# A change to a kernel

A Trainium2 kernel in raw Bass. Each change is traced through the code before it is run; then its result is given, and at the end why.

## The inputs

From the reference program:

~~~python
kernel_name = 'mk_xattn_seq_d1_seqx_r4_860e7f'
~~~

The reference program's inputs, by name, type and shape:

~~~text
x: float32 [8, 256, 320]
ctx_2048: float32 [8, 120, 512]
fside_Bx4x4_0: float32 [8, 4, 4]
L0_xattn_w_q: float32 [320, 320]
L0_xattn_w_k: float32 [512, 320]
L0_xattn_w_v: float32 [512, 320]
L0_xattn_w_k_ip: float32 [512, 320]
L0_xattn_w_v_ip: float32 [512, 320]
L0_xattn_w_out: float32 [320, 320]
L0_xattn_b_out: float32 [320]
~~~

## The kernel

This version passes the check below. Parts that the changes do not touch are left out, as marked.

~~~python
from contextlib import ExitStack
import concourse.bass as bass
from concourse import mybir
F32 = mybir.dt.float32
F32R = mybir.dt.float32r
ALU = mybir.AluOpType
ACT = mybir.ActivationFunctionType
X = mybir.AxisListType.X
P = 128
B, S, D, C = 8, 256, 320, 512
H, DH = 20, 16
TEXT, IP = 112, 8
KEYS = TEXT + IP
BOX = IP // 2
GRID = 16
PAIRS = H // 2
QT = S // P
CC = C // P
XC = 3
DP = XC * P
GROUP = 4
GROUPS = H // GROUP
HPC = P // DH
SCALE = float(DH) ** -0.5
NEG = -10000.0 / SCALE
STACK = 3 * 32
# ... lines 27 to 36 left out
TW = DH + 2
# ... lines 38 to 57 left out
        for ab in range(2):
# ... lines 59 to 67 left out
def build(nc, xT, x, ctxT, ctx_ipT, bbox, wq, wk, wv, wk_ip, wv_ip, w_out, b_out, consts, out):
    ctx = ExitStack()
    with ctx:
        def sb(name, shape, dt=F32):
            return ctx.enter_context(nc.sbuf_tensor(name, shape, dt))
        def sem(name):
            return ctx.enter_context(nc.semaphore(name))
        k_dram = nc.dram_tensor("k_dram", (B, 2, 3, DH, 4, XC, KEYS), F32, kind="Internal").ap()
        q_dram = nc.dram_tensor("q_dram", (2, 2, 3, DH, 4, XC, S), F32, kind="Internal").ap()
# ... lines 77 to 81 left out
        ctx_raw = raw[:, 2 * CC * DP:].rearrange("p (j n) -> p j n", j=CC)
        probs = raw[0:TEXT, 0:PAIRS * 2 * S].rearrange("p (a n) -> p a n", a=PAIRS)
        vt_more = sb("vt", [P, B * VB])
        vt = vt_more[0:TEXT].rearrange("p (b n) -> p b n", b=B)
        wq_raw = vt_more[:, 0:XC * DP].rearrange("p (j n) -> p j n", j=XC)
        wv_raw = vt_more[:, XC * DP:XC * DP + CC * D].rearrange("p (j n) -> p j n", j=CC)
        ctx_hl = sb("ctx_hl", [P, 2, CC * B * TEXT], F32R)
        ctx_h, ctx_l = (ctx_hl[:, n].rearrange("p (j n) -> p j n", j=CC) for n in range(2))
        vr = ctx_hl[:, 0, 0:B * D].bitcast(F32).rearrange("p (b n) -> p b n", b=B)
        cip_raw = sb("cip_raw", [P, CC, P])
        cip_h, cip_l = (sb(n, [P, CC, P], F32R) for n in ("cip_h", "cip_l"))
        key_w = sb("key_w", [P, 4, CC * DP], F32R)
        wk_h, wk_l, wkip_h, wkip_l = (key_w[:, n].rearrange("p (j n) -> p j n", j=CC) for n in range(4))
        key_w_flat = key_w[:].rearrange("p s n -> p (s n)")
        wq_h, wq_l = (sb(n, [P, XC, DP], F32R) for n in ("wq_h", "wq_l"))
# ... lines 97 to 105 stand in the diff
        inside = sb("inside", [P, QT, B, BOX])
        some = sb("some", [P, QT, B])
        mask = sb("mask", [P, QT, B, IP])
        bias = sb("bias", [P, D])
        x_raw = sb("x_raw", [P, XC, S])
        x_h, x_l = (sb(n, [P, XC, S], F32R) for n in ("x_h", "x_l"))
        q_h, q_l = (sb(n, [P, XC, S], F32R) for n in ("q_h", "q_l"))
        qs = [sb("qs0", [P, PAIRS, S], F32R)[:],
              key_w_flat[:, 2 * CC * DP:2 * CC * DP + PAIRS * S].rearrange("p (a n) -> p a n", a=PAIRS)]
        ks = [sb("ks0", [P, 2, PAIRS, KEYS], F32R),
              key_w_flat[:, 0:2 * PAIRS * KEYS].rearrange("p (s a n) -> p s a n", a=PAIRS, s=2)]
        negmax = sb("negmax", [P, QT, 2, PAIRS])
        shift = sb("shift", [64, S], F32R)
        shift_h, shift_l = shift[0:H], shift[32:32 + H]
        ips = sb("ips", [P, QT, H, IP])
# ... lines 121 to 124 left out
        ipr = sb("ipr", [P, QT, H])
        ipp = sb("ipp", [P, QT, XC * HPC, IP])
        pip = sb("pip", [P, XC, S], F32R)
        vipn = sb("vipn", [B * IP, D])
        vm = sb("vm", [P, D])
        vip_h, vip_l = (sb(n, [P, D], F32R) for n in ("vip_h", "vip_l"))
        on_h, on_l = (ctx_hl[:, 1, n * XC * S:(n + 1) * XC * S].rearrange("p (c n) -> p c n", c=XC) for n in range(2))
        xb = sb("xb", [P, QT, D])
# ... lines 133 to 136 left out
        t_banks = psum("t_banks", 1024)
        t_bank = [t_banks[:, 0:512], t_banks[:, 512:1024]]
        t_both = t_banks[:].rearrange("p (t n) -> p t n", t=QT)
# ... lines 140 to 154 stand in the diff
        va_ready, va_done = sem("va_ready"), sem("va_done")
        a_ready, a_max, a_used = sem("a_ready"), sem("a_max"), sem("a_used")
        shift_ready, sh_done, sl_done, shift_in = (sem(n) for n in ("shift_ready", "sh_done", "sl_done", "shift_in"))
        ipm_done, ipd_done, ipe_done, ipz_done, ipr_done, ipp_done = (
            sem(n) for n in ("ipm_done", "ipd_done", "ipe_done", "ipz_done", "ipr_done", "ipp_done"))
        ipt_ready, pih_done, pil_done = sem("ipt_ready"), sem("pih_done"), sem("pil_done")
        vm_done, viph_done, vip_done = sem("vm_done"), sem("viph_done"), sem("vip_done")
        b_ready, p_done = sem("b_ready"), sem("p_done")
        t_ready, t_copied, tq_ready, rq_done, onq_done = (
            sem(n) for n in ("t_ready", "t_copied", "tq_ready", "rq_done", "onq_done"))
        o_ready, onh_done, onl_done = (sem(n) for n in ("o_ready", "onh_done", "onl_done"))
        out_ready, xb_done, y_done, y_stored = (sem(n) for n in ("out_ready", "xb_done", "y_done", "y_stored"))
# ... lines 167 to 180 left out
        wvip_h, wvip_l = (w[:, :, 0:D] for w in (wkip_h, wkip_l))
        wo_raw = ctx_raw[:, 0:XC, 0:D]
        WO_SPLIT = split_of(wo_in, 16, wo_h[:], wo_l[:], wo_raw)
        VIP_SPLIT = split_of(vip_w_in, 16, wvip_h, wvip_l, vip_w_raw)
        EARLY = 2 * XC
        pair_parts = (slice(0, EARLY), slice(EARLY, PAIRS))
# ... lines 187 to 191 left out
            return (t.rearrange("r a n -> r (a n)") if part == 0 else
                    t.rearrange("r (j m) n -> r j (m n)", m=2)).bitcast(F32)
        def exists(b):
# ... lines 195 to 200 stand in the diff
            for b in range(B):
                step(b, b % 2)
        block = ctx.enter_context(nc.Block())
        @block.sync
        def _(sp):
# ... lines 206 to 210 left out
            sp.dma_start(x_raw[:], xT[0]).then_inc(x_in, 16)
# ... lines 212 to 218 left out
            def load_x(c):
                sp.wait_ge(xl_done, c)
                sp.wait_ge(xh_done, c)
                sp.dma_start(x_raw[:], xT[c]).then_inc(x_in, 16)
            def keys(c, k, part):
                for ab in range(2):
                    rows = slice(3 * DH * ab, 3 * DH * (ab + 1))
                    sp.dma_start(pairs_of(ks[k][rows, ab], part),
                                 rows_of(k_dram[c, ab].rearrange("b d j m n -> (b d) j m n"), part)
                                 ).then_inc(ks_in[part], 16)
            def store_queries(c, k):
# ... lines 230 to 232 left out
                for done, tile, blocks in ((qh_done, q_h, slice(0, 3, 2)), (ql_done, q_l, slice(1, 2))):
                    sp.wait_ge(done, 2 * (c + 1))
                    for ab in range(2):
                        src = tile[64 * ab:64 * ab + 64].rearrange("p m n -> p (m n)").bitcast(F32)
                        dst = q_dram[k, ab, blocks].rearrange("b d j m n -> (d j) b (m n)")
                        sp.dma_start(dst, src.unsqueeze(1).to_broadcast(list(dst.shape))).then_inc(q_stored, 16)
            def queries(c, k, part):
# ... lines 240 to 253 stand in the diff
                    sp.dma_start(qs[k][r:r + 2, :, :].bitcast(F32), rows.bitcast(F32)).then_inc(shift_in, 16)
            def store(b):
                sp.wait_ge(y_done, QT * (b + 1))
                sp.dma_start(out[b].rearrange("(t p) d -> p t d", p=P), y[:]).then_inc(y_stored, 16)
            def residual(b):
# ... lines 259 to 270 stand in the diff
                    load_x(b + 4)
# ... lines 272 to 284 stand in the diff
                    sp.wait_ge(b_ready, PAIRS * (b + 1))
                    keys(b + 2, k, 1)
                    queries(b + 2, k, 1)
                if exists(b + 1):
                    shifts(b + 1, 1 - k)
# ... lines 290 to 296 left out
            store_queries(0, 0)
            load_x(2)
            for part in range(2):
# ... lines 300 to 309 stand in the diff
            sp.wait_ge(marked, 2)
            sp.dma_start(ks[1][STACK:STACK + SHIFT].rearrange("r s a n -> r (s a n)").bitcast(F32),
# ... lines 312 to 331 stand in the diff
                sp.dma_start(out[B - 1, t * P:(t + 1) * P], y[:, t]).then_inc(y_stored, 16)
            sp.wait_ge(y_stored, 16 * (B + 1))
        @block.tensor
        def _(pe):
            def three(out_ap, products, start=True, stop=True, **more):
                for n, (lhsT, rhs) in enumerate(products):
                    mm = pe.matmul(out_ap, lhsT, rhs, start=start and n == 0, stop=stop and n == len(products) - 1, **more)
                return mm
            def image_keys():
# ... lines 341 to 362 stand in the diff
                three(spare[1][:, 0:D],
                      [(t[:, j, :], w[:, j, :]) for j in range(CC)
                       for t, w in ((cip_h, wvip_h), (cip_h, wvip_l), (cip_l, wvip_h))]).then_inc(vipn_ready, 1)
            def project_q(c, chunks=range(XC)):
# ... lines 367 to 369 left out
                for m in chunks:
                    cols = slice(m * P, (m + 1) * P)
# ... lines 372 to 374 left out
                    mm = three(spare[m // 2][:, S * (m % 2):S * (m % 2) + S], prods)
                    if m:
                        mm.then_inc(q_ready, 1)
            def project_v(b):
                if b >= 4:
                    pe.wait_ge(va_done, b - 3)
                n = slice(b * TEXT, (b + 1) * TEXT)
                three(v_bank[b % 4][0:TEXT, 0:D],
                      [(t[:, j, n], w[:, j, :]) for j in range(CC)
                       for t, w in ((ctx_h, wv_h), (ctx_h, wv_l), (ctx_l, wv_h))]).then_inc(va_ready, 1)
            def a_free(c, n):
                if n >= 2:
                    pe.wait_ge(a_used, 2 * GROUPS * c + n - 1)
                elif n == 0 and c:
                    pe.wait_ge(sl_done, c)
            def score_a(c, k, n):
# ... lines 391 to 395 left out
                for p in range(2):
                    mm = pe.matmul(a_bank[n % 2][:, 2 * KEYS * p:2 * KEYS * (p + 1)].rearrange("p (s n) -> p s n", s=2),
# ... lines 398 to 400 left out
                mm.then_inc(a_ready, 1)
            def transpose_max(c):
                pe.wait_ge(a_max, 2 * GROUPS * (c + 1))
                pe.wait_ge(a_used, 2 * GROUPS * (c + 1))
                for t in range(QT):
                    mm = pe.transpose(a_bank[0][0:H, t * P:(t + 1) * P], negmax[:, t].rearrange("p a n -> p (a n)"), ident)
                mm.then_inc(shift_ready, 1)
# ... lines 408 to 413 left out
            def score_b(b, k, p):
                if p == 0:
                    pe.wait_ge(shift_in, 32 * (b + 1))
                b_free(b, p)
                banks = b_banks(b)
                for ab in range(2):
                    mm = pe.matmul(banks[p % len(banks)][0:TEXT, S * ab:S * ab + S],
                                   ks[k][0:STACK + SHIFT, ab, p, 0:TEXT],
                                   qs[k][0:STACK + SHIFT, p, :], start=True, stop=True)
                mm.then_inc(b_ready, 1)
            def transpose_ip(b, banks):
                pe.wait_ge(ipp_done, b + 1)
                for c in range(XC):
                    for t in range(QT):
                        at = S * (c % 2) + t * P
                        mm = pe.transpose(banks[c // 2][0:HPC * IP, at:at + P],
                                          ipp[:, t, HPC * c:HPC * (c + 1), :].rearrange("p h n -> p (h n)"), ident)
                    if c:
                        mm.then_inc(ipt_ready, 1)
            def text_out(b, part, at=None):
# ... lines 434 to 440 left out
                for g in range(2 * part, min(2 * part + 2, GROUPS)):
                    for j in range(GROUP):
                        h = GROUP * g + j
                        mm = pe.matmul(bk[32 * j:32 * j + 32, S * (g % 2):S * (g % 2) + S],
# ... lines 445 to 447 left out
                mm.then_inc(t_ready, 1)
# ... lines 449 to 451 left out
            def queries_first(b):
# ... lines 453 to 458 left out
                for g in range(GROUPS):
                    mm = rows_first(t_bank[0], w * g, 0, g)
                mm.then_inc(tq_ready, 1)
# ... lines 462 to 475 left out
            def outputs(b):
                image_ready(b)
                pe.wait_ge(onq_done, b + 1)
                for chunks in ((0, 1), (2,)):
                    for c in chunks:
                        for t in range(QT):
                            at = S * (c % 2) + t * P
                            heads_first(t_bank[c // 2][:, at:at + P], t, c, start=t == 0 and c != 1)
                    for c in chunks:
                        mm = image_out(t_bank[c // 2][:, S * (c % 2):S * (c % 2) + S], c)
                    mm.then_inc(o_ready, 1)
            def project_out(b, t, chunks=range(XC), each=False):
                q = slice(t * P, (t + 1) * P)
                for j in chunks:
# ... lines 490 to 495 left out
                    mm = three(spare[t][:, 0:D], [(o[:, j, q], w[:, j, :]) for o, w in prods],
                               start=j == 0, stop=j == XC - 1)
                if j == XC - 1:
                    mm.then_inc(out_ready, 1)
            def spare_free(b, t):
                if exists(b + 2):
                    pe.wait_ge(ql_done, 2 * (b + 2) + t + 1)
                else:
                    pe.wait_ge(y_done, QT * (b - 2) + t + 1)
            def step(b, k):
                c = b + 1
                if not exists(c):
                    last_step(b, k)
                    return
                def both(p):
                    b_free(b, p)
                    score_a(c, 1 - k, p)
                    score_b(b, k, p)
                def out_half(t):
                    if exists(b - 1):
                        spare_free(b, t)
# ... lines 517 to 530 stand in the diff
                both(4)
                both(5)
                text_out(b, 0)
# ... lines 534 to 543 left out
                if exists(b + 3):
                    if exists(b - 1):
                        pe.wait_ge(y_done, QT * b)
                    else:
                        pe.wait_ge(ql_done, 2 * (b + 3))
                    project_q(b + 3, [0])
                queries_first(b)
                if exists(b + 3):
# ... lines 552 to 561 stand in the diff
                score_b(b, k, 6)
                score_b(b, k, 7)
                text_out(b, 0)
                project_out(b - 1, 1)
                score_b(b, k, 8)
                score_b(b, k, 9)
# ... lines 568 to 570 left out
                def chunk_rows(n):
                    pe.wait_ge(t_copied, 3 * b + n + 1)
                    for t in range(QT):
                        for g in range(2 * n, min(2 * n + 2, GROUPS)):
                            at = 2 * w * t + w * (g % 2)
                            mm = rows_first(rows_at[n], at, t, g)
                    mm.then_inc(tq_ready, 1)
                def chunk_outputs(n):
# ... lines 579 to 581 left out
                    image_out(outs_at[n][:, 0:S], n).then_inc(o_ready, 1)
# ... lines 583 to 595 left out
                        project_out(b, t, [j], each=True)
            project_k(0)
            project_k(1)
# ... lines 599 to 622 stand in the diff
            project_q(2)
            project_v(7)
            every_step(pe, step)
        @block.scalar
        def _(act):
            copy = nc.scalar.copy
            nc.scalar.preload_act_table_set("natural_log_exp_and_others")
            def split(n):
                loaded, count, hi, _, raw = splits[n]
                act.wait_ge(loaded, count)
                copy(hi, raw).then_inc(high, 1)
            def split_x(c):
                act.wait_ge(x_in, 16 * (c + 1))
                if c:
                    act.wait_ge(q_ready, 2 * c)
                copy(x_h[:, 0:2, :], x_raw[:, 0:2, :])
                copy(x_h[64:P, 2, :], x_raw[64:P, 2, :]).then_inc(xh_done, 1)
            def high_q(c, part):
# ... lines 641 to 643 left out
                if part == 0:
                    copy(q_h[:, 0:2, :], spare[0].rearrange("p (m n) -> p m n", m=2)).then_inc(qh_done, 1)
                else:
                    copy(q_h[:, 2, :], spare[1][:, 0:S]).then_inc(qh_done, 1)
            def high_shift(c):
                act.wait_ge(shift_ready, c + 1)
# ... lines 650 to 655 stand in the diff
                    act.wait_ge(ipp_done, c)
                nc.scalar.activation(ipe[:], ipd[:], ACT.Exp, scale=SCALE).then_inc(ipe_done, 1)
            def probabilities(b, p):
                act.wait_ge(b_ready, PAIRS * b + p + 1)
                if p in (0, 4, 8) and b:
                    act.wait_ge(t_ready, 3 * (b - 1) + p // 4 + 1)
                nc.scalar.activation(probs[:, p, :], b_banks(b)[p % len(b_banks(b))][0:TEXT, :], ACT.Exp,
                                     scale=SCALE).then_inc(p_done, 1)
            def high_ip(b):
# ... lines 665 to 668 left out
                copy(pip[0:64, 0:2, :], banks[0][0:64, :].rearrange("p (m n) -> p m n", m=2)).then_inc(pih_done, 1)
                act.wait_ge(ipt_ready, 2 * b + 2)
                copy(pip[0:64, 2, :], banks[1][0:64, 0:S]).then_inc(pih_done, 1)
            def copy_text(b, part, at=None):
                act.wait_ge(t_ready, 3 * b + part + 1)
# ... lines 674 to 681 stand in the diff
                     src[:, 0:S * n].rearrange("p (g n) -> p g n", g=n)).then_inc(t_copied, 1)
            def high_out(b):
                act.wait_ge(o_ready, 2 * b + 1)
                if b:
                    act.wait_ge(out_ready, QT * b)
                copy(on_h[:, 0:2, :], t_bank[0].rearrange("p (c n) -> p c n", c=2)).then_inc(onh_done, 1)
                act.wait_ge(o_ready, 2 * b + 2)
                copy(on_l[0:64, 2, :], t_bank[1][0:64, 0:S]).then_inc(onh_done, 1)
            def step(b, k):
                c = b + 1
# ... lines 692 to 700 stand in the diff
                    probabilities(b, p)
                copy_text(b, 1)
                high_shift(c)
                copy_text(b, 2)
                high_ip(b)
                image_exp(c)
                if exists(b + 3):
                    high_q(b + 3, 0)
                    high_q(b + 3, 1)
# ... lines 710 to 718 stand in the diff
                copy_text(b, 0)
                probabilities(b, 8)
                probabilities(b, 9)
                copy_text(b, 1)
                copy_text(b, 2, at=b_bank[0])
                for n, at in enumerate((t_bank[0], t_bank[1], a_bank[0])):
# ... lines 725 to 727 left out
                    if n < 2:
                        copy(on_h[:, n, :], at[:, 0:S]).then_inc(onh_done, 1)
                    else:
                        copy(on_l[0:64, n, :], at[0:64, 0:S]).then_inc(onh_done, 1)
            def copy_v(b):
                act.wait_ge(va_ready, b + 1)
                copy(vt[:, b, 0:H * VW].rearrange("p (h d) -> p h d", h=H)[:, :, 0:DH],
                     v_bank[b % 4][0:TEXT, 0:D].rearrange("p (h d) -> p h d", h=H)).then_inc(va_done, 1)
            for n in range(KEY_SPLIT[1]):
                split(n)
            act.wait_ge(zeroed, 1)
            split_x(0)
            for n in range(KEY_SPLIT[1], V_SPLIT):
                split(n)
            high_q(0, 0)
            high_q(0, 1)
# ... lines 744 to 772 stand in the diff
        @block.vector
        def _(dve):
            sub = lambda o, a, b: nc.vector.tensor_tensor(o, a, b, ALU.subtract)
            def split(n):
                _, _, hi, lo, raw = splits[n]
                dve.wait_ge(high, n + 1)
                sub(lo, raw, hi).then_inc(low, 1)
            steps = 0
            def chained(ins):
                nonlocal steps
                steps += 1
                ins.then_inc(mask_step, 1)
                dve.wait_ge(mask_step, steps)
            def box_mask():
                dve.wait_ge(box_in, 16)
                for t in range(QT):
# ... lines 789 to 794 left out
                    chained(nc.vector.tensor_reduce(some[:, t], o, X, ALU.max))
                    nc.vector.tensor_scalar(mask[:, t, :, 0:BOX], some[:, t].unsqueeze(2).to_broadcast([P, B, BOX]),
                                            NEG, None, ALU.mult)
                    nc.vector.tensor_scalar(mask[:, t, :, BOX:IP], o, -NEG, NEG, ALU.mult, ALU.add).then_inc(mask_ready, 1)
                dve.wait_ge(mask_ready, QT)
# ... lines 800 to 806 stand in the diff
                    b4 = slice(4 * half, 4 * half + 4)
                    for m in range(XC):
                        dve.wait_ge(kh_done, XC * half + m + 2)
                        sub(kc_l[:, b4, m, 0:TEXT], bank[2 * m + half][:, 0:448].rearrange("p (b n) -> p b n", b=4),
                            kc_h[:, b4, m, 0:TEXT]).then_inc(kl_done, 1)
            def low_q(c, part):
                dve.wait_ge(qh_done, 2 * c + part + 1)
                if part == 0:
                    sub(q_l[:, 0:2, :], spare[0].rearrange("p (m n) -> p m n", m=2), q_h[:, 0:2, :]).then_inc(ql_done, 1)
                else:
                    sub(q_l[:, 2, :], spare[1][:, 0:S], q_h[:, 2, :]).then_inc(ql_done, 1)
            def read_a(c, n):
                t, g = n % QT, n // QT
                heads = slice(GROUP * g, GROUP * (g + 1))
                dve.wait_ge(a_ready, 2 * GROUPS * c + n + 1)
# ... lines 822 to 824 left out
                s = a_bank[n % 2][:, 0:GROUP * KEYS].rearrange("p (h n) -> p h n", h=GROUP)
                nc.vector.tensor_reduce(negmax[:, t, :, 2 * g:2 * g + 2].rearrange("p a q -> p q a"),
                                        s[:, :, 0:TEXT].rearrange("p (q a) n -> p q a n", a=2), X, ALU.max,
# ... lines 828 to 831 left out
            def image_max(c):
                dve.wait_ge(a_used, 2 * GROUPS * (c + 1))
                nc.vector.tensor_reduce(ipm[:], ips[:], X, ALU.max).then_inc(ipm_done, 1)
            def low_shift(c):
                dve.wait_ge(sh_done, c + 1)
                if c:
                    dve.wait_ge(shift_in, 32 * c)
                sub(shift_l, a_bank[0][0:H, 0:S], shift_h).then_inc(sl_done, 1)
            def image_sum(c):
                dve.wait_ge(ipe_done, c + 1)
                nc.vector.tensor_reduce(ipz[:], ipe[:], X, ALU.add).then_inc(ipz_done, 1)
                dve.wait_ge(ipz_done, c + 1)
                if c:
                    dve.wait_ge(ipp_done, c)
                nc.vector.reciprocal(ipr[:], ipz[:]).then_inc(ipr_done, 1)
            def low_ip(b):
                banks = ip_banks(b)
                dve.wait_ge(pih_done, 2 * b + 1)
                sub(pip[64:P, 0:2, :], banks[0][0:64, :].rearrange("p (m n) -> p m n", m=2),
                    pip[0:64, 0:2, :]).then_inc(pil_done, 1)
                dve.wait_ge(pih_done, 2 * b + 2)
                sub(pip[64:P, 2, :], banks[1][0:64, 0:S], pip[0:64, 2, :]).then_inc(pil_done, 1)
            def normalise(n, src, heads, count):
                dve.wait_ge(tq_ready, n + 1)
# ... lines 856 to 861 stand in the diff
                nc.vector.tensor_tensor(on_q.rearrange("p t (h d) -> p t h d", d=DH)[:, :, heads, :], src[:, :, :, 0:DH],
                                        inv.unsqueeze(3).to_broadcast([P, QT, count, DH]), ALU.mult).then_inc(onq_done, 1)
            def low_out(b):
                dve.wait_ge(onh_done, 2 * b + 1)
                sub(on_l[:, 0:2, :], t_bank[0].rearrange("p (c n) -> p c n", c=2), on_h[:, 0:2, :]).then_inc(onl_done, 1)
                dve.wait_ge(onh_done, 2 * b + 2)
                last_chunk(t_bank[1])
            def last_chunk(at):
                sub(on_l[64:P, 2, :], at[0:64, 0:S], on_l[0:64, 2, :]).then_inc(onl_done, 1)
            def add_residual(b, t):
                dve.wait_ge(out_ready, QT * b + t + 1)
                if t == 0:
# ... lines 874 to 879 stand in the diff
                normalise(b, src, slice(0, H), H)
            def step(b, k):
                c = b + 1
                if not exists(c):
# ... lines 884 to 887 left out
                if exists(b - 1):
# ... lines 889 to 891 left out
                if exists(b - 1):
# ... lines 893 to 907 left out
            def last_step(b, k):
# ... lines 909 to 912 left out
                def chunk(n, at):
                    heads = slice(HPC * n, min(HPC * (n + 1), H))
                    count = heads.stop - heads.start
                    src = at[:, 0:QT * 2 * GROUP * TW].rearrange("p (t h d) -> p t h d", t=QT, d=TW)
                    normalise(b + n, src[:, :, 0:count], heads, count)
                def low_chunk(n, at):
                    dve.wait_ge(onh_done, 2 * b + n + 1)
                    if n < 2:
                        sub(on_l[:, n, :], at[:, 0:S], on_h[:, n, :]).then_inc(onl_done, 1)
# ... lines 922 to 930 left out
                add_residual(b, 1)
            for n in range(V_SPLIT):
                split(n)
# ... lines 934 to 941 stand in the diff
            for ab in range(2):
                nc.vector.tensor_copy(
                    ks[0][STACK:STACK + SHIFT, ab],
                    con[STACK:STACK + SHIFT, SHIFT_ROWS + ab:SHIFT_ROWS + ab + 1].unsqueeze(2)
                    .to_broadcast([SHIFT, PAIRS, KEYS])).then_inc(marked, 1)
            box_mask()
            for n in range(2 * GROUPS):
# ... lines 949 to 957 stand in the diff
            sub = lambda o, a, b: nc.gpsimd.tensor_tensor(o, a, b, ALU.subtract)
            nc.gpsimd.memset(x_h[0:64, 2, :].bitcast(F32), 0.0).then_inc(zeroed, 1)
            nc.gpsimd.memset(ks[0][0:STACK].bitcast(F32), 0.0).then_inc(zeroed, 1)
            nc.gpsimd.memset(ipp[:], 0.0).then_inc(zeroed, 1)
            def split_x(c):
# ... lines 963 to 969 stand in the diff
                if c:
                    pool.wait_ge(o_ready, 2 * c)
                pool.wait_ge(vm_done, c + 1)
                nc.gpsimd.tensor_tensor(vip_h[:], vm[:], con[:, BLOCK:BLOCK + D], ALU.mult).then_inc(viph_done, 1)
                pool.wait_ge(viph_done, c + 1)
                sub(vip_l[:], vm[:], vip_h[:]).then_inc(vip_done, 1)
            def image_shift(c):
# ... lines 977 to 979 left out
                nc.gpsimd.tensor_tensor(ipd[:], ips[:], ipm[:].unsqueeze(3).to_broadcast([P, QT, H, IP]),
# ... lines 981 to 987 left out
            def residual(b):
                pool.wait_ge(xres_in, 16 * (b + 1))
                if b:
                    pool.wait_ge(y_done, QT * b)
                else:
                    pool.wait_ge(bias_in, 16)
                nc.gpsimd.tensor_tensor(xb[:], x_res[:], bias[:].unsqueeze(1).to_broadcast([P, QT, D]),
                                        ALU.add).then_inc(xb_done, 1)
            def step(b, k):
                if exists(b + 3):
                    split_x(b + 3)
                image_values(b)
                residual(b)
                if exists(b + 1):
                    image_shift(b + 1)
                    image_norm(b + 1)
            pool.wait_ge(zeroed, 3)
            split_x(0)
            pool.wait_ge(high, V_SPLIT)
            pool.wait_ge(low, V_SPLIT)
            nc.gpsimd.memset(vt, 1.0).then_inc(zeroed, 1)
            split_x(1)
            pool.wait_ge(k_ready, 7)
            nc.gpsimd.memset(ks[1][0:STACK].bitcast(F32), 0.0).then_inc(zeroed, 1)
            split_x(2)
            image_shift(0)
            image_norm(0)
            every_step(pool, step)
def kernel(x, ctx_2048, fside_Bx4x4_0, L0_xattn_w_q, L0_xattn_w_k, L0_xattn_w_v, L0_xattn_w_k_ip,
# ... lines 1017 to 1023 left out
    def by_chunk(rows):
        return np.ascontiguousarray(rows.reshape(-1, P, rows.shape[1]).transpose(1, 0, 2))
# ... lines 1026 to 1049 left out
        args.append(nc.dram_tensor(name, a.shape, mybir.dt.from_np(a.dtype), kind="ExternalInput").ap())
# ... lines 1051 to 1054 left out
~~~

## The check

Each version is built for the chip and then run in the instruction-level simulator with its race detector on. The run must end, and the outputs must be finite and agree with the reference within bounds. A version can fail by a data race, a semaphore race, a deadlock, NaN or inf, wrong values, a read of memory that it has not written, or a refusal by the build. The simulator fills memory that was never written with NaN and refuses most reads of bytes that still belong to an earlier tile. The race detector takes semaphore waits and drains, with what follows from them, as order. Queue order serves between TensorE's matmuls and transposes, except in the row-tile case below; on another engine it does not order a compute instruction's write after an earlier compute instruction's read, whatever the distance. It also counts as data races, when nothing orders them, two engines on one PSUM bank and 32-partition quadrant, reads included; two matmuls from different row tiles of one tiling mode into one bank and quadrant; and two Pool instructions in which different Q7 cores both read or both write the same 16 partitions, the cores being counted from each operand's start partition. A wait on an engine's compute instruction covers its earlier compute instructions. Most reads of SBUF or PSUM bytes last written under another tensor's name are refused, padding included.

## Change 1, to the kernel above

~~~diff
--- before.py
+++ after.py
@@ -97,9 +97,9 @@
         wv_h, wv_l = (sb(n, [P, CC, D], F32R) for n in ("wv_h", "wv_l"))
         wo_h, wo_l = (sb(n, [P, XC, D], F32R) for n in ("wo_h", "wo_l"))
         late = sb("late", [P, 2 * B * XC * KEYS])
-        x_res, y, on_q = (late[:, n * QT * D:(n + 1) * QT * D].rearrange("p (t n) -> p t n", t=QT) for n in range(3))
-        tsb = late[:, 3 * QT * D:3 * QT * D + GROUPS * S].rearrange("p (g n) -> p g n", g=GROUPS)
-        rq = late[:, 3 * QT * D + GROUPS * S:3 * QT * D + GROUPS * S + QT * H].rearrange("p (t h) -> p t h", t=QT)
+        x_res, on_q, y = (late[:, n * QT * D:(n + 1) * QT * D].rearrange("p (t n) -> p t n", t=QT) for n in range(3))
+        tsb = sb("tsb", [P, GROUPS, S])
+        rq = sb("rq", [P, QT, H])
         kc_h, kc_l = (late[:, n * B * XC * KEYS:(n + 1) * B * XC * KEYS].bitcast(F32R)
                       .rearrange("p (b m n) -> p b m n", b=B, m=XC) for n in range(2))
         box = sb("box", [P, B, BOX, 4])
@@ -140,15 +140,17 @@
         spare = [psum(f"spare{n}")[:] for n in range(2)]
         bank = a_bank + b_bank + t_bank
         v_bank = bank[2:6]
+        ik_bank = spare[1][:, S:S + XC * B * IP]
         wk_ctx_in = [sem(f"wk_ctx_in{j}") for j in range(CC)]
         kip_in, vip_w_in, wq_in, wv_in, wo_in = (sem(n) for n in ("kip_in", "vip_w_in", "wq_in", "wv_in", "wo_in"))
         con_in, box_in, bias_in = (sem(n) for n in ("con_in", "box_in", "bias_in"))
-        x_in, xres_in, vr_first_in, vr_in = (sem(n) for n in ("x_in", "xres_in", "vr_first_in", "vr_in"))
+        x_in, xres_in = sem("x_in"), sem("xres_in")
+        vr_in = [sem(f"vr_in{n}") for n in range(3)]
         ks_in, qs_in = ([sem(f"{n}{part}") for part in range(2)] for n in ("ks_in", "qs_in"))
         high, low = sem("high"), sem("low")
         zeroed, marked, marks_in, mask_ready, mask_step = (sem(n) for n in ("zeroed", "marked", "marks_in", "mask_ready", "mask_step"))
         k_ready, kh_done, kl_done = (sem(n) for n in ("k_ready", "kh_done", "kl_done"))
-        k_stored = [sem(f"k_stored{n}") for n in range(3)]
+        k_stored = [sem(f"k_stored{n}") for n in range(B)]
         vipn_ready, vipn_done, vipn_stored = (sem(n) for n in ("vipn_ready", "vipn_done", "vipn_stored"))
         xh_done, xl_done = sem("xh_done"), sem("xl_done")
         q_ready, qh_done, ql_done, q_stored = (sem(n) for n in ("q_ready", "qh_done", "ql_done", "q_stored"))
@@ -195,6 +197,7 @@
             return not isinstance(b, int) or 0 <= b < B
         def b_banks(b):
             return b_bank if exists(b + 1) else b_bank + a_bank
+        VR_PARTS = (slice(0, 1), slice(1, 4), slice(4, B))
         def ip_banks(b):
             return b_bank if exists(b + 1) else spare
         def every_step(engine, step):
@@ -240,14 +243,12 @@
                 sp.wait_ge(q_stored, 16 * 4 * (c + 1))
                 sp.dma_start(pairs_of(qs[k][0:STACK], part),
                              rows_of(q_dram[k].rearrange("a b d j m n -> (a b d) j m n"), part)).then_inc(qs_in[part], 16)
-            def store_keys(batches, stored):
-                one = batches.stop - batches.start == 1
-                for tile, blocks in (((kc_h, slice(0, 2)), (kc_l, slice(2, 3))) if one else
-                                     ((kc_h, slice(0, 1)), (kc_h, slice(1, 2)), (kc_l, slice(2, 3)))):
+            def store_keys(c):
+                for tile, blocks in ((kc_h, slice(0, 2)), (kc_l, slice(2, 3))):
                     for ab in range(2):
-                        src = tile[64 * ab:64 * ab + 64, batches].rearrange("p b m n -> p b (m n)").bitcast(F32)
-                        dst = k_dram[batches, ab, blocks].rearrange("c b d j m n -> (d j) b c (m n)")
-                        sp.dma_start(dst, src.unsqueeze(1).to_broadcast(list(dst.shape))).then_inc(stored, 16)
+                        src = tile[64 * ab:64 * ab + 64, c].rearrange("p m n -> p (m n)").bitcast(F32)
+                        dst = k_dram[c, ab, blocks].rearrange("b d j m n -> (d j) b (m n)")
+                        sp.dma_start(dst, src.unsqueeze(1).to_broadcast(list(dst.shape))).then_inc(k_stored[c], 16)
             def shifts(c, k):
                 for r, done, rows in ((STACK, sh_done, shift_h), (STACK + 2, sl_done, shift_l)):
                     sp.wait_ge(done, c + 1)
@@ -259,12 +260,15 @@
                 if b:
                     sp.wait_ge(xb_done, b)
                 sp.dma_start(x_res[:], x[b].rearrange("(t p) d -> p t d", p=P)).then_inc(xres_in, 16)
-            def load_vr(batches, loaded):
+            def load_vr(part):
+                batches = VR_PARTS[part]
                 for n in range(2):
                     sp.dma_start(vr[64 * n:64 * n + 64, batches],
                                  vip_dram[:, batches].unsqueeze(0).to_broadcast([HPC, IP, batches.stop - batches.start, D])
-                                 ).then_inc(loaded, 16)
+                                 ).then_inc(vr_in[part], 16)
+            storing = {0: (3, 4), 1: (5, 6), 2: (7,)}
             def step(b, k):
+                stores = storing.get(b, ())
                 if exists(b + 2):
                     store_queries(b + 2, k)
                 if exists(b + 4):
@@ -272,13 +276,19 @@
                 if b == 0:
                     sp.wait_ge(va_ready, B)
                     sp.wait_ge(vipn_stored, 16)
-                    load_vr(slice(0, 1), vr_first_in)
-                    load_vr(slice(1, B), vr_in)
-                residual(b)
+                    load_vr(0)
+                if stores:
+                    store_keys(stores[0])
                 if exists(b + 2):
+                    sp.wait_ge(k_stored[b + 2], 64)
                     sp.wait_ge(b_ready, PAIRS * b + EARLY)
                     keys(b + 2, k, 0)
                     queries(b + 2, k, 0)
+                residual(b)
+                if stores[1:]:
+                    store_keys(stores[1])
+                if b < 2:
+                    load_vr(b + 1)
                 if exists(b - 1):
                     store(b - 1)
                 if exists(b + 2):
@@ -300,10 +310,10 @@
                 queries(0, 0, part)
             sp.wait_ge(kh_done, 4)
             sp.wait_ge(kl_done, 4)
-            store_keys(slice(0, 1), k_stored[0])
-            store_keys(slice(1, 2), k_stored[1])
+            store_keys(0)
+            store_keys(1)
             sp.wait_ge(zeroed, 2)
-            sp.wait_ge(k_stored[0], 16 * 4)
+            sp.wait_ge(k_stored[0], 64)
             for part in range(2):
                 keys(0, 0, part)
             sp.wait_ge(zeroed, 5)
@@ -312,20 +322,16 @@
                          ks[0][STACK:STACK + SHIFT].rearrange("r s a n -> r (s a n)").bitcast(F32)).then_inc(marks_in, 16)
             store_queries(1, 1)
             load_x(3)
-            sp.wait_ge(k_stored[1], 16 * 4)
+            sp.wait_ge(k_stored[1], 64)
             for part in range(2):
                 sp.wait_ge(ks_in[part], 16 * 2)
                 keys(1, 1, part)
-            sp.wait_ge(kh_done, 7)
-            sp.wait_ge(kl_done, 7)
-            store_keys(slice(2, B), k_stored[2])
             sp.wait_ge(vipn_done, 1)
             for part in range(2):
                 sp.wait_ge(qs_in[part], 16)
                 queries(1, 1, part)
             sp.dma_start(vip_dram.rearrange("k b n -> (k b) n"), vipn[:]).then_inc(vipn_stored, 16)
-            shifts(0, 0)
-            sp.wait_ge(k_stored[2], 16 * 6)
+            store_keys(2)
             every_step(sp, step)
             for t in range(QT):
                 sp.wait_ge(y_done, QT * (B - 1) + t + 1)
@@ -341,22 +347,29 @@
                 pe.wait_ge(high, K_SPLIT)
                 pe.wait_ge(low, K_SPLIT)
                 for m in range(XC):
-                    mm = three(spare[0][:, 64 * m:64 * m + 64],
-                               [(w[:, j, m * P:(m + 1) * P], t[:, j, 0:B * IP]) for j in range(CC)
-                                for w, t in ((wkip_h, cip_h), (wkip_h, cip_l), (wkip_l, cip_h))])
+                    for j in range(CC):
+                        for n, (w, t) in enumerate(((wkip_h, cip_h), (wkip_h, cip_l), (wkip_l, cip_h))):
+                            mm = pe.matmul(ik_bank[:, 64 * m:64 * m + 64], w[:, j, m * P:(m + 1) * P], t[:, j, 0:B * IP],
+                                           start=j == 0 and n == 0, stop=j == CC - 1 and n == 2)
+                            yield
                 mm.then_inc(k_ready, 1)
-            def project_k(j):
+            def project_k(j, between=()):
+                more = iter(between)
                 pe.wait_ge(high, KEY_SPLIT[j])
                 pe.wait_ge(low, KEY_SPLIT[j])
                 for half in range(2):
                     n = slice(half * 448, half * 448 + 448)
                     for m in range(XC):
                         w_hi, w_lo = (w[:, j, m * P:(m + 1) * P] for w in (wk_h, wk_l))
-                        mm = three(bank[2 * m + half][:, 0:448],
-                                   [(w_hi, ctx_h[:, j, n]), (w_hi, ctx_l[:, j, n]), (w_lo, ctx_h[:, j, n])],
-                                   start=j == 0, stop=j == CC - 1)
+                        for i, (w, t) in enumerate(((w_hi, ctx_h), (w_hi, ctx_l), (w_lo, ctx_h))):
+                            mm = pe.matmul(bank[2 * m + half][:, 0:448], w, t[:, j, n],
+                                           start=j == 0 and i == 0, stop=j == CC - 1 and i == 2)
+                            next(more, None)
+                            next(more, None)
                         if j == CC - 1:
                             mm.then_inc(k_ready, 1)
+                for _ in more:
+                    pass
             def image_values():
                 pe.wait_ge(high, VIP_SPLIT)
                 pe.wait_ge(low, VIP_SPLIT)
@@ -517,14 +530,16 @@
                         project_out(b - 1, t)
                 score_a(c, 1 - k, 0)
                 score_a(c, 1 - k, 1)
-                if exists(b - 1):
-                    outputs(b - 1)
-                else:
+                if not exists(b - 1):
                     pe.wait_ge(va_done, B)
                     pe.wait_ge(low, len(splits))
                     pe.wait_ge(marks_in, 16)
+                elif exists(b + 2):
+                    outputs(b - 1)
                 score_b(b, k, 0)
                 score_b(b, k, 1)
+                if not exists(b + 2):
+                    outputs(b - 1)
                 both(2)
                 both(3)
                 out_half(0)
@@ -552,10 +567,12 @@
                     project_q(b + 3, [1, 2])
             def last_step(b, k):
                 w = GROUP * TW
+                for p in range(4):
+                    score_b(b, k, p)
                 outputs(b - 1)
                 pe.wait_ge(y_done, QT * (b - 1))
                 transpose_ip(b, spare)
-                for p in range(6):
+                for p in range(4, 6):
                     score_b(b, k, p)
                 pe.wait_ge(pil_done, 2 * (b + 1))
                 project_out(b - 1, 0)
@@ -599,24 +616,22 @@
             pe.wait_ge(high, Q_SPLIT)
             pe.wait_ge(low, Q_SPLIT)
             project_q(0)
-            project_k(2)
+            project_k(2, image_keys())
+            project_k(3)
             pe.wait_ge(ql_done, 2)
-            image_keys()
-            project_k(3)
             pe.wait_ge(kl_done, 1)
             project_q(1)
             pe.wait_ge(high, V_SPLIT)
             pe.wait_ge(low, V_SPLIT)
             pe.wait_ge(kl_done, 7)
-            for b in range(3):
-                project_v(b)
-            fill = [lambda: project_v(3), image_values, lambda: project_v(4), lambda: project_v(5), lambda: project_v(6)]
+            project_v(0)
+            project_v(1)
+            pe.wait_ge(ql_done, 4)
+            image_values()
             for g in range(GROUPS):
                 score_a(0, 0, 2 * g)
                 score_a(0, 0, 2 * g + 1)
-                if g == 1:
-                    pe.wait_ge(ql_done, 4)
-                fill[g]()
+                project_v(2 + g)
             pe.wait_ge(con_in, 16)
             transpose_max(0)
             pe.wait_ge(vipn_done, 1)
@@ -650,6 +665,8 @@
                 if c:
                     act.wait_ge(shift_in, 32 * c)
                 copy(shift_h, a_bank[0][0:H, 0:S]).then_inc(sh_done, 1)
+                if c == 0:
+                    act.wait_ge(sh_done, 1)
             def image_exp(c):
                 act.wait_ge(ipd_done, c + 1)
                 if c:
@@ -674,8 +691,6 @@
                 if part == 0:
                     if b:
                         act.wait_ge(tq_ready, b)
-                    else:
-                        act.wait_ge(k_stored[2], 16 * 6)
                 n = min(2, GROUPS - 2 * part)
                 src = at if at is not None else t_bank[part % 2]
                 copy(tsb[:, 2 * part:2 * part + n, :],
@@ -692,9 +707,13 @@
                 if not exists(c):
                     last_step(b, k)
                     return
-                if exists(b - 1):
+                if exists(b - 1) and exists(b + 2):
                     high_out(b - 1)
-                for p in range(6):
+                for p in range(2):
+                    probabilities(b, p)
+                if exists(b - 1) and not exists(b + 2):
+                    high_out(b - 1)
+                for p in range(2, 6):
                     probabilities(b, p)
                 copy_text(b, 0)
                 for p in range(6, PAIRS):
@@ -710,9 +729,9 @@
                 if exists(b + 4):
                     split_x(b + 4)
             def last_step(b, k):
-                high_out(b - 1)
                 for p in range(2):
                     probabilities(b, p)
+                high_out(b - 1)
                 high_ip(b)
                 for p in range(2, 8):
                     probabilities(b, p)
@@ -744,29 +763,32 @@
             split_x(1)
             split(WO_SPLIT - 1)
             act.wait_ge(k_ready, 1)
-            split(VIP_SPLIT - 1)
             for m in range(XC):
-                ins = copy(kc_h[:, :, m, TEXT:KEYS], spare[0][:, 64 * m:64 * m + 64].rearrange("p (n b) -> p b n", b=B))
+                ins = copy(kc_h[:, :, m, TEXT:KEYS], ik_bank[:, 64 * m:64 * m + 64].rearrange("p (n b) -> p b n", b=B))
             ins.then_inc(kh_done, 1)
             for half in range(2):
                 for m in range(XC):
                     act.wait_ge(k_ready, XC * half + m + 2)
                     copy(kc_h[:, 4 * half:4 * half + 4, m, 0:TEXT],
                          bank[2 * m + half][:, 0:448].rearrange("p (b n) -> p b n", b=4)).then_inc(kh_done, 1)
+            split(VIP_SPLIT - 1)
             high_q(1, 0)
             high_q(1, 1)
+            act.wait_ge(zeroed, 4)
+            copy_v(0)
+            copy_v(1)
             split_x(2)
-            act.wait_ge(zeroed, 4)
-            for b in range(4):
-                copy_v(b)
             act.wait_ge(vipn_ready, 1)
             copy(vipn[:], spare[1][0:B * IP, 0:D]).then_inc(vipn_done, 1)
-            for b in range(4, B - 1):
+            for b in range(2, B - 1):
                 copy_v(b)
             high_shift(0)
-            image_exp(0)
+            nc.scalar.dma_start(qs[0][STACK:STACK + 2, :, :].bitcast(F32), shift_h.bitcast(F32)).then_inc(shift_in, 16)
+            act.wait_ge(sl_done, 1)
+            nc.scalar.dma_start(qs[0][STACK + 2:STACK + 4, :, :].bitcast(F32), shift_l.bitcast(F32)).then_inc(shift_in, 16)
             high_q(2, 0)
             high_q(2, 1)
+            image_exp(0)
             copy_v(B - 1)
             split_x(3)
             every_step(act, step)
@@ -800,7 +822,7 @@
             def low_keys():
                 dve.wait_ge(kh_done, 1)
                 for m in range(XC):
-                    ins = sub(kc_l[:, :, m, TEXT:KEYS], spare[0][:, 64 * m:64 * m + 64].rearrange("p (n b) -> p b n", b=B),
+                    ins = sub(kc_l[:, :, m, TEXT:KEYS], ik_bank[:, 64 * m:64 * m + 64].rearrange("p (n b) -> p b n", b=B),
                               kc_h[:, :, m, TEXT:KEYS])
                 ins.then_inc(kl_done, 1)
                 for half in range(2):
@@ -856,6 +878,9 @@
                 if n:
                     dve.wait_ge(onq_done, n)
                     dve.wait_ge(o_ready, 2 * min(n, B - 1))
+                else:
+                    for c in range(4):
+                        dve.wait_ge(k_stored[c], 64)
                 inv = rq[:, :, heads]
                 nc.vector.reciprocal(inv, src[:, :, :, DH]).then_inc(rq_done, 1)
                 dve.wait_ge(rq_done, n + 1)
@@ -874,6 +899,9 @@
                     dve.wait_ge(xb_done, b + 1)
                     if b:
                         dve.wait_ge(y_stored, 16 * b)
+                    else:
+                        for c in range(3, 6):
+                            dve.wait_ge(k_stored[c], 64)
                 nc.vector.tensor_tensor(y[:, t, :], spare[t][:, 0:D], xb[:, t, :], ALU.add).then_inc(y_done, 1)
             def all_heads(b):
                 src = t_both[:, :, 0:GROUPS * GROUP * TW].rearrange("p t (h d) -> p t h d", d=TW)
@@ -934,8 +962,8 @@
             low_q(0, 0)
             low_q(0, 1)
             split(WO_SPLIT - 1)
+            low_keys()
             split(VIP_SPLIT - 1)
-            low_keys()
             dve.wait_ge(con_in, 16)
             low_q(1, 0)
             low_q(1, 1)
@@ -949,9 +977,9 @@
                 read_a(0, n)
             image_max(0)
             low_shift(0)
-            image_sum(0)
             low_q(2, 0)
             low_q(2, 1)
+            image_sum(0)
             every_step(dve, step)
         @block.gpsimd
         def _(pool):
@@ -963,7 +991,7 @@
                 pool.wait_ge(xh_done, c + 1)
                 sub(x_l[:], x_raw[:], x_h[:]).then_inc(xl_done, 1)
             def image_values(c):
-                pool.wait_ge(vr_in if c else vr_first_in, 32)
+                pool.wait_ge(vr_in[0 if c == 0 else 1 if c < 4 else 2], 32)
                 if c:
                     pool.wait_ge(vip_done, c)
                 nc.gpsimd.tensor_tensor(vm[:], vr[:, c], con[:, BLOCK:BLOCK + D], ALU.mult).then_inc(vm_done, 1)
~~~

### Trace

1. Hunks in order.
- `late`: `on_q` and `y` swap places. `tsb` [P,5,256] and `rq` [P,2,20] become their own tensors, 5120 + 160 bytes per partition more.
- `ik_bank` = `spare[1]` columns 256 to 448. `vr_in` has three semaphores and `k_stored` has eight.
- `VR_PARTS` is batches 0, 1-3, 4-7. `store_keys(c)` stores one batch. `load_vr(part)` and `storing` are new.
- SP `step`: `residual(b)` moves after the early keys. The waits `kh_done`/`kl_done` 7, `k_stored[2]` 96 and `shifts(0, 0)` go.
- PE: `image_keys` is a generator fed into `project_k(2, ...)`, ahead of `pe.wait_ge(ql_done, 2)`. The fill order changes, and `outputs(b - 1)` moves later for b = 6 and 7.
- ACT: ACT issues the `shift_in` DMAs for c = 0. `copy_text` loses its `k_stored` wait. `high_out`, `copy_v` and the VIP split move.
- DVE: `k_stored` waits enter `normalise` and `add_residual`. `low_keys` reads `ik_bank`, and `image_sum(0)` moves.
- Pool: new `vr_in` index.

2. `late` overlap. `kc_h` batch c covers floats 360c to 360c+360, and `kc_l` starts at 2880. `x_res` 0-640 meets batches 0 and 1. SP has waited `k_stored[0]` and `k_stored[1]` at 64 before `every_step`. `on_q` 640-1280 meets batches 1 to 3, and `for c in range(4)` waits on those. `y` 1280-1920 meets batches 3, 4 and 5, and `range(3, 6)` waits on those. Each `store_keys` issues 2 tiles x 2 `ab` = 4 DMAs, 64 in all, so the count is exact. `tsb` no longer touches keys, so its dropped wait is unnecessary.

3. Are keys complete before their store? Batches 0 to 3 need `kh_done`/`kl_done` 4, waited before `store_keys(0)`. Batch 4 is stored in step 0 after `sp.wait_ge(va_ready, B)`. PE passes `pe.wait_ge(kl_done, 7)` before `project_v(0)`, and DVE reaches `kl_done` 7 only after `kh_done` 7. The removed waits are replaced transitively.

4. Key loads: step b waits `k_stored[b + 2]` at 64. Step 0 needs batch 2, stored before the steps. Step 1 needs 3, stored in step 0. Step 2 needs 4, step 3 needs 5, and step 5 needs 7, stored in step 2. Each store is issued ahead of its wait.

5. `vr` parts: Pool needs part 0 at c = 0, part 1 for 1-3 and part 2 for 4-7, each two DMAs = 32. They are issued in SP steps 0, 0 and 1, all after `va_ready` 8, so `ctx_h` is free.

6. Can the later `residual(b)` close a cycle? SP first waits `b_ready` 10b+6. PE's scores in step b need `read_a`, whose `ips` is freed by `image_shift(b)` in Pool step b-1, which needs `residual(b - 1)` but not `residual(b)`. No cycle. `add_residual(0, 0)` needs `k_stored[5]`, issued at the start of SP step 1 after `load_x(5)`. That rests on step 0 work and the split at the head of Pool step 1, so it ends.

7. Initial shifts: ACT waits `sh_done` 1 before the high DMA and `sl_done` 1 before the low one, each giving 16. `score_b` for b = 0 waits for the full 32.

8. The generator: `image_keys` yields 3 x 12 = 36 matmuls. `project_k(2)` has 2 x 3 x 3 = 18 matmuls with two `next` calls each, which is 36, and the drain loop reaches `mm.then_inc(k_ready, 1)`. This becomes the first `k_ready`, as ACT expects. `project_k(3)` adds six more.

9. Who else uses bank `spare[1]` then? `project_q(0)` writes chunk 2 into `spare[1][:, 0:S]`. ACT reads it in `copy(q_h[:, 2, :], spare[1][:, 0:S])`, and DVE in `sub(q_l[:, 2, :], spare[1][:, 0:S], ...)`. Both belong to `high_q(0, 1)`/`low_q(0, 1)`. The bytes 0-256 and 256-448 are disjoint, but a bank is 512 fp32, so both are one bank on all four quadrants. The Trainium skill's PSUM page says a TensorE write beside a ScalarE or VectorE read in one bank and quadrant collides even at disjoint columns.

10. Does a wait order them? Before, `pe.wait_ge(ql_done, 2)` stood before `image_keys()`. Now `project_q(0)` is followed directly by `project_k(2, image_keys())`, and `ql_done` 2 comes only after `project_k(3)`. The waits in between are `high`/`low` at `KEY_SPLIT[2]` and `K_SPLIT`.

11. Could `K_SPLIT` imply the reads? The definitions of the earlier splits are left out. ACT runs splits up to `V_SPLIT` before `high_q(0, 0)`, and DVE runs `range(V_SPLIT)` before `low_q(0, 0)`. Only `WO_SPLIT - 1` and `VIP_SPLIT - 1` come after, and they belong to other weights. In the old code the VIP split ran only after `k_ready` 1, the signal of `image_keys`. Hence the count PE needs can be met before either read. In the other direction, ACT's query read needs only the query result, and ACT reaches `act.wait_ge(k_ready, 1)` later. Nothing orders PE's `ik_bank` writes against these reads.

12. Other places. `project_q(1)` waits `ql_done` 2 and `kl_done` 1 before reusing the spares. `image_values` writes `spare[1][:, 0:320]` after `kl_done` 7 and `ql_done` 4. In steps 6 and 7, `score_b` before `outputs` reuses `b_bank` after `high_ip`/`low_ip`. The body of `b_free` is left out, so that is undecided. The last step's first `a_bank` use is covered by `shift_in` 256 and by `a_used` in `transpose_max`. The SBUF total cannot be formed from the printed lines.

13. Weighing: stores, overlays and semaphore counts hold. The forecast is a PSUM bank race at start-up: the image-key matmuls in `spare[1]` columns 256-448 against ACT's and DVE's reads of query 0 in columns 0-256. It is independent of the unseen `b_free` and comes earlier. Space at the build is a smaller risk.

Verdict before the run: it fails with a data race (chance of passing: 14 in 100).

### Result

The version failed with a data race.

~~~text
PsumBankConflict: PSUM bank conflict (core 0): PE WRITE(spare1) and the earlier Activation READ(spare1) both use PSUM bank 7, partitions 0-31, and nothing orders them: the earlier instruction is Activation instruction #16 and engine PE is only synchronized with Activation instructions through #13.
Prior Instruction I-2126 : ACT TensorCopy wait:S[q_ready]>=2 out=[dt.float32r@q_h_set+512:[[768, 128], [1, 256]]] in=[dt.float32@spare1_set:[[512, 128], [1, 256]]]  update:S[qh_done]++1
Current Instruction I-426 :  PE Matmult wait:S[low]>=11 out=[dt.float32@spare1_set+256:[[512, 128], [1, 64]]] in=[dt.float32r@cip_h_set:[[512, 128], [1, 64]], dt.float32r@key_w_set+3072:[[6144, 128], [1, 128]]] start_tensor_calc=True stop_tensor_calc=False tile_size=(128, 128) tile_position=(0, 0) 
~~~

## Trying a fix

Steps 9 to 11 found it: bank 7 is `spare1`, I-426 writes the first image-key columns from 256, and Activation #16 reads query chunk 2 at `q_ready` 2. PE knows Activation only through #13. `pe.wait_ge(ql_done, 2)` has to precede the interleaved `project_k(2, image_keys())`.

~~~diff
--- before.py
+++ after.py
@@ -617,7 +617,7 @@
             pe.wait_ge(low, Q_SPLIT)
             project_q(0)
+            pe.wait_ge(ql_done, 2)
             project_k(2, image_keys())
             project_k(3)
-            pe.wait_ge(ql_done, 2)
             pe.wait_ge(kl_done, 1)
             project_q(1)
~~~

`ql_done` 2 follows both DVE reads of query 0, and each follows ACT's `qh_done`, so both engines have left the bank before the first image-key matmul. `project_k(2)` without its generator signals nothing, so the earlier wait should close no cycle, and no count changes. The remaining risk is a fault hidden until now, chiefly `score_b` ahead of `outputs` in steps 6 and 7, where `b_free` is not printed. Chance of passing: 77 in 100.

The patched version passed the check.

The run confirms that `ql_done` 2 before `project_k(2, image_keys())` orders the bank and closes no cycle; the patched version was not run on a chip. It cures the fault and keeps the interleaving. It gives up the freedom of `project_k(2)` to start before the query-0 reads end. Inside `image_keys()`, the same wait would free only the first matmul. The run does not prove the `score_b` order alone.

## Why change 1 failed

Two engines on one PSUM bank and 32-partition quadrant need order, reads included and even at disjoint columns. The check and the Trainium skill's PSUM page both state this. Before the change, `image_keys()` wrote `spare[0]`, and `pe.wait_ge(ql_done, 2)` stood ahead of it. That wait covered the reads of query 0 in both spare banks, ACT's as well as DVE's, because `low_q(0, 1)` itself waits for `qh_done` 2.

Results on a chip could be wrong: overlapping accesses raise `PSUM_COLLISION` and the reads mostly return wrong data. Whether they overlap in time was not run.

The trace in hindsight. The forecast was right, and steps 9 and 10 decided it. Step 11 rested partly on the left-out definitions of the splits. The message settles that doubt for ACT's read, since the waits PE had made order it only through Activation #13. It does not name DVE's read, which comes after ACT's. Step 9 calls 0-256 and 256-448 bytes; they are fp32 columns. Step 12 left `b_free` undecided and the SBUF total unformed. The failing version reached the simulator, so space did not refuse it. The patched version keeps the `score_b` order, the `k_stored` waits and the new buffers unchanged, and it passed. That bears them out together under the check, though none was tested alone.

To carry over. When matmuls move ahead of a wait or into the spare columns of a PSUM bank, list every ACT and DVE access, read or write, to that bank in the quadrants that the matmuls write, and find what orders each before or after them, whatever the columns.
